# A change to a kernel

A Trainium2 kernel in raw Bass. Each change is traced through the code before it is run; then its result is given, and at the end why.

## The inputs

From the reference program:

~~~python
kernel_name = 'mk_decoder_preln_d1_seqx_r4_4fed4c'
~~~

The reference program's inputs, by name, type and shape:

~~~text
x: float32 [16, 128, 256]
ctx_1024: float32 [16, 128, 256]
L0_attn_mu0: float32 [256]
L0_attn_Wx0: float32 [160, 256]
L0_attn_Wx2: float32 [256, 160]
L0_attn_x_bias: float32 [5, 256]
L0_attn_rW: float32 [128, 256]
L0_attn_wA: float32 [64, 256]
L0_attn_wB: float32 [128, 64]
L0_attn_wb: float32 [128]
L0_attn_kW: float32 [128, 256]
L0_attn_vW: float32 [256, 256]
L0_attn_gA: float32 [64, 256]
L0_attn_gB: float32 [256, 64]
L0_attn_gb: float32 [256]
L0_attn_bonus: float32 [4, 32]
L0_attn_ln_g: float32 [256]
L0_attn_ln_b: float32 [256]
L0_attn_oW: float32 [256, 256]
L0_xattn_Wq: float32 [1024, 256]
L0_xattn_bq: float32 [1024]
L0_xattn_Wk: float32 [1024, 256]
L0_xattn_bk: float32 [1024]
L0_xattn_Wv: float32 [1024, 256]
L0_xattn_bv: float32 [1024]
L0_xattn_Wo: float32 [256, 1024]
L0_xattn_bo: float32 [256]
L0_ffn_router_prob: float32 [4, 512, 4]
L0_ffn_norm_w: float32 [256]
L0_ffn_norm_b: float32 [256]
L0_ffn_q_w: float32 [256, 256]
L0_ffn_q_b: float32 [256]
L0_ffn_k_w: float32 [256, 256]
L0_ffn_k_b: float32 [256]
L0_ffn_v_w: float32 [256, 256]
L0_ffn_v_b: float32 [256]
L0_ffn_o_w: float32 [256, 256]
L0_ffn_o_b: float32 [256]
~~~

## The kernel

This version passes the check below. Parts that the changes do not touch are left out, as marked.

~~~python
from contextlib import ExitStack
import concourse.bass as bass
from concourse import mybir
F32 = mybir.dt.float32
I32 = mybir.dt.int32
ALU = mybir.AluOpType
ACT = mybir.ActivationFunctionType
AX_X = mybir.AxisListType.X
P = 128
B = 16
D = 256
KT = D // P
# ... lines 13 to 15 left out
NMIX, PLR, GLR = 5, 32, 64
# ... lines 17 to 24 stand in the diff
PAIRS = 4
NG = SB * J // PAIRS
NE, NH_C = 4, 8
NTE = P // NE
DH_C = D // NH_C
WIDTH = [D >> e for e in range(NE)]
# ... lines 31 to 33 left out
        self.sem, self.lag, self.per = sem, lag, per
    def now(self, step, k=None):
        return (step - self.lag) * self.per + (self.per if k is None else k)
    def before(self, step):
        return (step - self.lag) * self.per
def decoder_layer(nc, a, out):
    ctx = ExitStack()
    with ctx:
        def sb(name, shape, dt=F32):
            return ctx.enter_context(nc.sbuf_tensor(name, shape, dt))
        def psum(name, shape):
            return ctx.enter_context(nc.psum_tensor(name, shape, F32))
        def sig(name, lag, per=1):
            return Signal(ctx.enter_context(nc.semaphore(name)), lag, per)
        w_x0 = sb("w_x0", [P, KT, NMIX * PLR])
        w_mix = sb("w_mix", [P, NMIX, D])
# ... lines 50 to 57 left out
        x_bias = sb("x_bias", [P, NMIX, KT])
        wb = sb("wb", [P, 1])
        bonus = sb("bonus", [P, 1])
        gb_bc = sb("gb_bc", [P, VD])
# ... lines 62 to 80 left out
        ob_valid = sb("ob_valid", [P, D])
# ... lines 82 to 90 stand in the diff
        a_xn = sb("a_xn", [P, D])
        a_xT = sb("a_xT", [P, KT, P + 1])
        delta = sb("delta", [P, KT, P])
        z0 = sb("z0", [P, KT, P])
        xx = sb("xx", [P, 2, P])
        mix = sb("mix", [P, NMIX, KT, P])
# ... lines 97 to 113 stand in the diff
        ctxT = sb("ctxT", [P, KT, P])
# ... lines 115 to 117 left out
        q_blk = sb("q_blk", [P, SB, J, PAR, H])
        k_st = sb("k_st", [P, SB, J, H])
# ... lines 120 to 141 left out
        pA = psum("pA", [P, 2, 512])
        pC = psum("pC", [P, 2, 512])
# ... lines 144 to 150 stand in the diff
        x_kept = sig("x_kept", A)
# ... lines 152 to 158 stand in the diff
        rk_ready = sig("rk_ready", A); v_ready = sig("v_ready", A)
# ... lines 160 to 170 stand in the diff
        ctx_loaded = sig("ctx_loaded", Bl, 16)
# ... lines 172 to 198 left out
        norm_a, norm_of_b, norm_c, norm_d, norm_o = (Norm(*x) for x in (
            ("norm_a", N, 3), ("norm_of_b", Bl, 3), ("norm_c", C, 3), ("norm_d", C, 4), ("norm_o", A, 4)))
        block = ctx.enter_context(nc.Block())
        def wait_apart(engine, *waits):
            waits = [(sem, value if isinstance(value, int) else engine.to_reg(value)) for sem, value in waits]
            engine.wait_ge(x_loaded.sem, 16)
            for sem, value in waits:
                engine.wait_ge(sem, value)
        def run(engine, body, computes=True):
            in_batch = lambda step: [lag <= step < B + lag for lag in (LAG_N, LAG_A, LAG_B, LAG_C)]
            for step in range(LAG_C + 1):
# ... lines 210 to 216 stand in the diff
                body(step, *in_batch(step))
            with engine.Fori(LAG_C + 1, B) as step:
# ... lines 219 to 238 left out
        weights_bc = [
# ... lines 240 to 250 left out
            (vb_bc[:], a["v_b"].to_broadcast([P, D])),
# ... lines 252 to 258 stand in the diff
            def load_weights():
                sp.wait_ge(zeroed.sem, 1)
                for dst, src in weights_a:
                    sp.dma_start(dst, src).then_inc(loaded_a.sem, 16)
                sp.wait_ge(zeroed_bc.sem, len(zero_fill_bc))
                for dst, src in weights_bc:
                    sp.dma_start(dst, src).then_inc(loaded_bc.sem, 16)
            def body(it, in_n, in_a, in_b, in_c):
                if in_b:
                    sp.wait_ge(kb_summed.sem, kb_summed.before(it))
                    sp.dma_start(ctxT[:], a["ctxT"][it - LAG_B].rearrange("(k p) t -> p k t", p=P)).then_inc(ctx_loaded.sem, 16)
                if in_n:
                    sp.wait_ge(a_normed.sem, a_normed.before(it))
# ... lines 272 to 289 left out
        def _(pool):
            for t in zero_fill:
                nc.gpsimd.memset(t if isinstance(t, bass.AP) else t[:], 0.0).then_inc(zeroed.sem, 1)
            pool.wait_ge(zeroed.sem, len(zero_fill))
            count = [0]
            def step_(ins):
                count[0] += 1
                ins.then_inc(made.sem, 1)
# ... lines 298 to 312 stand in the diff
                step_(nc.gpsimd.affine_select(out=m, in_=m, compare_op=ALU.is_ge, fill=0.0, base=0,
                                              pattern=[[-2 * s, n], [0, s]], channel_multiplier=1))
# ... lines 315 to 331 stand in the diff
                for r in range(NEWTON):
                    steps = ((n.t, n.y, n.y, ALU.mult), (n.t, n.t, n.v, ALU.mult),
                             (n.t, three_halves, n.t, ALU.subtract), (n.y, n.y, n.t, ALU.mult))
                    for k, (o, p0, p1, op) in enumerate(steps):
# ... lines 336 to 338 left out
            def body(it, in_n, in_a, in_b, in_c):
# ... lines 340 to 346 left out
                if in_a:
                    pool.wait_ge(edec_ready.sem, edec_ready.before(it))
                    wait_apart(pool, (c_parts.sem, c_parts.now(it)))
                    for l, src, c in ((1, c_ex, 1), (1, c_ex, 3), (0, c_rest, 1), (0, c_ex, 2)):
                        nc.gpsimd.tensor_copy(decay[:, l, c * CHUNK:(c + 1) * CHUNK],
                                              src[:, c * CHUNK:(c + 1) * CHUNK]).then_inc(decay_pool.sem, 1)
                if in_a:
                    last_mix = slice(NMIX - 1, NMIX)
                    pool.wait_ge(mix_ready.sem, mix_ready.now(it))
                    pool.wait_ge(delta_ready.sem, delta_ready.now(it))
                    nc.gpsimd.tensor_tensor(ud[:, last_mix], mix[:, last_mix], delta[:].unsqueeze(1), ALU.mult).then_inc(ud_last.sem, 1)
                    pool.wait_ge(ud_last.sem, ud_last.now(it))
                    pool.wait_ge(v_summed.sem, v_summed.before(it))
# ... lines 360 to 368 stand in the diff
                    pool.wait_ge(k_moved.sem, k_moved.now(it))
                    nc.gpsimd.tensor_tensor(k_st[:], k_st[:], bk[:].unsqueeze(1).unsqueeze(1).to_broadcast([P, SB, J, H]),
                                            ALU.add).then_inc(kb_ready.sem, 1)
                if in_a:
                    nc.gpsimd.tensor_tensor(f_k[:, 2:NL], edec[:, 2:NL], kT[:].unsqueeze(1).to_broadcast([P, NL - 2, P]),
                                            ALU.mult).then_inc(fk_ready.sem, 1)
# ... lines 375 to 397 left out
        def _(pe):
            mm = nc.tensor.matmul
# ... lines 400 to 403 left out
            def project(out_, lhs, rhs, n=KT):
                for k in range(n):
                    last = mm(out_, lhs(k), rhs(k), start=(k == 0), stop=(k == n - 1))
                return last
            def b_project(bank, w, rhs, c0, c1):
# ... lines 409 to 424 stand in the diff
                    s, jh = g // 2, g % 2
                    last = mm(pB[:, 1, g * 64:(g + 1) * 64], q_blk[:, s, jh * PAIRS:(jh + 1) * PAIRS, :, :],
                              k_st[:, s, jh * PAIRS:(jh + 1) * PAIRS, :], start=True, stop=True)
# ... lines 428 to 440 left out
            def body(it, in_n, in_a, in_b, in_c):
# ... lines 442 to 449 left out
                if in_a:
                    pe.wait_ge(z0_ready.sem, z0_ready.now(it))
                    project(pA[:, 1, 0:P], lambda k: w_x0[:, k, 0:P], lambda k: z0[:, k, :])
                    project(pA[0:PLR, 1, P:2 * P], lambda k: w_x0[:, k, P:P + PLR], lambda k: z0[:, k, :])\
                        .then_inc(xx_summed.sem, 1)
                if in_b:
# ... lines 456 to 463 stand in the diff
                    if not isinstance(it, int) or it > LAG_C:
                        pe.wait_ge(ocT_ready.sem, ocT_ready.before(it))
                    turn(pC[:, 1, :], b_xn, b_turned)
# ... lines 467 to 475 stand in the diff
                    b_project(1, w_kb, ctx_of, 4, 8).then_inc(kb_summed.sem, 1)
                if in_a:
                    pe.wait_ge(w1_ready.sem, w1_ready.now(it))
                    mm(pA[:, 1, 3 * P:4 * P], w_wgb[0:GLR, 0:KD], wg[0:GLR, :], start=True, stop=True)\
# ... lines 480 to 510 left out
                if in_a:
                    pe.wait_ge(g1_ready.sem, g1_ready.now(it))
                    pe.wait_ge(v_ready.sem, v_ready.now(it))
# ... lines 514 to 531 stand in the diff
                    pe.wait_ge(vc_ready.sem, vc_ready.now(it))
                    for m in range(KT):
# ... lines 534 to 551 stand in the diff
                    pe.wait_ge(vg_moved.sem, vg_moved.now(it))
                    b_values(0, NG).then_inc(ob_summed.sem, 1)
                if in_c:
                    pe.wait_ge(sc_exp.sem, sc_exp.now(it))
                    for h in range(NH_C):
                        last = nc.tensor.transpose(pC[:, h // 4, (h % 4) * P:(h % 4 + 1) * P], c_e[:, h, :], ident[:])
# ... lines 558 to 584 left out
        def _(act):
            go = nc.scalar.activation
            def valid(dst, src, scale, bias):
                for k in range(KT):
                    e0 = 0
                    while e0 < NE and WIDTH[e0] > k * P:
                        rows = min(P, WIDTH[e0] - k * P)
# ... lines 592 to 598 left out
                        else:
                            last = go(dst[0:rows, k, cols], psl, ACT.Identity, scale=scale[0:rows, k:k + 1],
                                      bias=bias[0:rows, k:k + 1])
                        e0 = e1
                return last
            def k_spread(it):
                act.wait_ge(kb_summed.sem, kb_summed.now(it))
                act.wait_ge(s_summed.sem, s_summed.before(it))
                for hh in range(2):
                    for par in range(PAR):
                        src = pB[hh * DH:(hh + 1) * DH, 1, :].rearrange("p (c r q g) -> p g r q c", c=H // 2, r=PAIRS, q=PAR)
# ... lines 610 to 622 stand in the diff
                if in_a:
                    act.wait_ge(a_turned.sem, a_turned.now(it))
# ... lines 625 to 627 left out
                    go(a_xT[:, :, 1:P + 1], pA[:, 0, 0:2 * P].rearrange("p (k t) -> p k t", k=KT), ACT.Copy)\
                        .then_inc(a_xT_ready.sem, 1)
# ... lines 630 to 637 stand in the diff
                    go(b_xT[:], pC[:, 1, 0:2 * P].rearrange("p (k t) -> p k t", k=KT), ACT.Copy)\
                        .then_inc(b_xT_ready.sem, 1)
                    act.wait_ge(vb_summed.sem, vb_summed.now(it))
# ... lines 641 to 647 stand in the diff
                    act.wait_ge(x1_ready.sem, x1_ready.before(it))
                    act.wait_ge(x_loaded.sem, x_loaded.before(it))
                    go(x_keep[:], x_in[:], ACT.Copy).then_inc(x_kept.sem, 1)
                    act.wait_ge(w_summed.sem, w_summed.now(it))
                    act.wait_ge(c_parts.sem, c_parts.before(it))
                    go(nw[:], pA[:, 1, 3 * P:4 * P], ACT.Exp, bias=wb[:, 0:1]).then_inc(w_exp.sem, 1)
                if in_b:
                    k_spread(it)
                if in_c:
                    act.wait_ge(c_turned.sem, c_turned.now(it))
# ... lines 658 to 670 stand in the diff
                    act.wait_ge(fq_ready.sem, fq_ready.before(it))
# ... lines 672 to 678 stand in the diff
                    act.wait_ge(qk_summed.sem, qk_summed.now(it))
                    for m in range(KT):
                        go(q_c[:, m, :], pC[:, 1, m * P:(m + 1) * P], ACT.Identity,
                           bias=qb_c[:, m:m + 1]).then_inc(qc_ready.sem, 1)
                    for m in range(KT):
                        for h in range(4):
                            rows = slice(h * DH_C, (h + 1) * DH_C)
                            last = go(k_blk[rows, m, h, :], pC[rows, 1, 256 + m * P:256 + (m + 1) * P], ACT.Identity,
                                      bias=kb_c[rows, m:m + 1])
                    last.then_inc(kc_ready.sem, 1)
                if in_a:
                    act.wait_ge(g_ready.sem, g_ready.now(it))
                    act.wait_ge(g_times.sem, g_times.before(it))
                    go(g_t[:], g_a[:], ACT.Tanh, scale=0.5).then_inc(g_tanh.sem, 1)
                if in_b:
                    act.wait_ge(s_summed.sem, s_summed.now(it))
                    act.wait_ge(s_shift.sem, s_shift.before(it))
                    for pair in range(PAIRS):
                        rows = slice(pair * 32, (pair + 1) * 32)
                        last = go(s_d[rows, :, :],
# ... lines 699 to 704 stand in the diff
                    go(s_e[:], s_sh[:], ACT.Exp).then_inc(s_exp.sem, 1)
                if in_c:
                    act.wait_ge(sc_nmax.sem, sc_nmax.now(it))
                    act.wait_ge(sc_recip.sem, sc_recip.before(it))
                    for h in range(NH_C):
                        last = go(c_e[:, h, :], pC[:, h // 4, (h % 4) * P:(h % 4 + 1) * P], ACT.Exp,
                                  scale=float(D) ** -0.5, bias=c_nm[:, h:h + 1], accum_out=c_sum[:, h:h + 1])
# ... lines 712 to 729 left out
        def _(dve):
# ... lines 731 to 733 left out
            def statistics(it, norms):
                for n, src in norms:
                    v.bn_stats(n.st[:], src[:]).then_inc(n.stats.sem, 1)
                for n, src in norms:
                    wait_apart(dve, (n.stats.sem, n.stats.now(it)))
                    v.bn_aggr(n.mv[:], n.st[:]).then_inc(n.aggr.sem, 1)
                for n, src in norms:
                    dve.wait_ge(n.aggr.sem, n.aggr.now(it))
                    v.tensor_scalar(n.v[:], n.mv[:, 1:2], EPS, 0.5, ALU.add, ALU.mult).then_inc(n.var_eps.sem, 1)
                for n, src in norms:
                    dve.wait_ge(n.var_eps.sem, n.var_eps.now(it))
                    v.tensor_scalar(n.bits[:], n.v[:].bitcast(I32), 1, None, ALU.logical_shift_right).then_inc(n.halved.sem, 1)
                for n, src in norms:
                    dve.wait_ge(n.halved.sem, n.halved.now(it))
                    v.tensor_scalar(n.y[:].bitcast(I32), n.bits[:], -1.0, RSQRT_BITS, ALU.mult, ALU.add).then_inc(n.guessed.sem, 1)
# ... lines 749 to 762 left out
            def normalise(it, src, dst, n, normed):
                dve.wait_ge(n.newton.sem, n.newton.now(it))
                v.tensor_scalar(dst[:], src[:], n.mv[:, 0:1], n.y[:, 0:1], ALU.subtract, ALU.mult).then_inc(normed.sem, 1)
            def q_spread(it, half):
                dve.wait_ge(qb_summed.sem, qb_summed.now(it, half + 1))
                c0, c1 = half * H // 4, (half + 1) * H // 4
                for hh in range(2):
                    rows = slice(hh * DH, (hh + 1) * DH)
                    for par in range(PAR):
                        src = pB[rows, 0, c0 * P:c1 * P].rearrange("p (c s q j) -> p s q j c", c=H // 4, s=SB, q=PAR)[:, :, par]
                        dst = q_blk[par * DH:(par + 1) * DH, :, :, par, 2 * c0 + hh:2 * c1:2]
                        bias = bq[rows, c0:c1].unsqueeze(1).unsqueeze(1).to_broadcast([DH, SB, J, H // 4])
                        last = v.tensor_tensor(dst, src, bias, ALU.add)
                last.then_inc(qb_ready.sem, 1)
            def shifted_mixes(it, r, i0, n):
                dve.wait_ge(mix_ready.sem, mix_ready.now(it, r + 1))
                d_b = delta[:].unsqueeze(1).to_broadcast([P, n, KT, P])
                v.tensor_tensor(ud[:, i0:i0 + n], mix[:, i0:i0 + n], d_b, ALU.mult).then_inc(ud_ready.sem, 1)
# ... lines 781 to 795 stand in the diff
                    dve.wait_ge(ud_last.sem, ud_last.before(it))
                    v.tensor_tensor(delta[:], a_xT[:, :, 0:P], a_xT[:, :, 1:P + 1], ALU.subtract).then_inc(delta_ready.sem, 1)
                    dve.wait_ge(delta_ready.sem, delta_ready.now(it))
                    dve.wait_ge(xx_summed.sem, xx_summed.before(it))
                    for k in range(KT):
                        v.scalar_tensor_tensor(z0[:, k, :], delta[:, k, :], mu0[:, k:k + 1], a_xT[:, k, 1:P + 1],
                                               ALU.mult, ALU.add).then_inc(z0_ready.sem, 1)
# ... lines 803 to 834 left out
                if in_a:
# ... lines 836 to 844 left out
                    for l in range(2, NL):
# ... lines 846 to 848 left out
                        ref = view(c_in[:])[:, :, 0, s - 1:s].to_broadcast([P, n, s])
                        v.tensor_tensor(view(decay[:, l, :])[:, :, 1, :], view(c_ex[:])[:, :, 1, :], ref, ALU.subtract)
                        v.tensor_tensor(view(decay[:, l, :])[:, :, 0, :], ref, view(c_in[:])[:, :, 0, :], ALU.subtract)\
                            .then_inc(decay_dve.sem, 2 if l > 2 else 1)
                if in_b:
# ... lines 854 to 859 stand in the diff
                        n = P // (2 * s)
# ... lines 861 to 868 stand in the diff
                    dve.wait_ge(edec_ready.sem, edec_ready.now(it))
                    for l in range(2, NL):
                        s = HALVES[l]
                        n = P // (2 * s)
# ... lines 873 to 894 stand in the diff
                    dve.wait_ge(s_max.sem, s_max.now(it))
# ... lines 896 to 902 stand in the diff
                    v.reduce_max(c_mx[:], pC[:].rearrange("p b (h k) -> p (b h) k", k=P), AX_X).then_inc(sc_max.sem, 1)
# ... lines 904 to 910 stand in the diff
# ... lines 911 to 914 left out
                    v.tensor_tensor(s_rm[:], s_r[:].unsqueeze(2).to_broadcast([P, NG, PAR]),
                                    par_mask[:].unsqueeze(1).to_broadcast([P, NG, PAR]), ALU.mult).then_inc(s_scale.sem, 1)
# ... lines 917 to 926 stand in the diff
                    for pair in range(PAIRS):
                        rows = slice(pair * 32, (pair + 1) * 32)
                        last = v.transpose(p_T[rows, :, pair, :, :].rearrange("p g a h -> p g (a h)"),
# ... lines 930 to 944 stand in the diff
# ... lines 945 to 947 left out
# ... lines 948 to 953 stand in the diff
# ... lines 954 to 957 left out
# ... lines 958 to 964 stand in the diff
                    dve.wait_ge(o_scaled.sem, o_scaled.now(it))
                    dve.wait_ge(o_turned.sem, o_turned.before(it))
                    v.tensor_tensor(o_f[:], o_g[:], gate_b[:], ALU.add).then_inc(o_final.sem, 1)
# ... lines 968 to 979 left out
                if in_c:
                    dve.wait_ge(yc_summed.sem, yc_summed.now(it))
                    dve.wait_ge(res_begun.sem, res_begun.now(it))
                    for e in range(NE):
                        rows = slice(e * NTE, (e + 1) * NTE)
# ... lines 985 to 995 left out
    row = lambda t: con(t.reshape(1, -1))
# ... lines 997 to 1022 left out
~~~

## The check

Each version is built for the chip and then run in the instruction-level simulator with its race detector on. The run must end, and the outputs must be finite and agree with the reference within bounds. A version can fail by a data race, a semaphore race, a deadlock, NaN or inf, wrong values, a read of memory that it has not written, or a refusal by the build. The simulator fills memory that was never written with NaN and refuses most reads of bytes that still belong to an earlier tile.

## Change 1, to the kernel above

~~~diff
--- before.py
+++ after.py
@@ -17,8 +17,9 @@
 KD, VD, NH_A = 128, 256, 4
 DK_A, DV_A = KD // NH_A, VD // NH_A
 CHUNK = 32
-HALVES = [64, 32, 16, 8, 4, 2, 1]
+HALVES = [64, 32, 16, 8, 4, 2]
 NL = len(HALVES)
+NCOPY = 2
 H, DH = 16, 64
 HD = H * DH
 SB, PAR, J = 8, 2, 8
@@ -82,9 +83,11 @@
         ident = sb("ident", [P, P])
         zeros = sb("zeros", [P, P])
         three_halves = sb("three_halves", [P, 1])
-        level_mask = sb("level_mask", [P, NL, NH_A, P // 2], I32)
-        head_ones = sb("head_ones", [P, NH_A])
+        level_mask = sb("level_mask", [P, NL - NCOPY, NH_A, P // 2], I32)
+        near_mask = sb("near_mask", [P, NH_A, P], I32)
+        ub_q = sb("ub_q", [P, P]); ub_k = sb("ub_k", [P, P])
         par_mask = sb("par_mask", [P, PAR])
+        slot_mask = sb("slot_mask", [P, 2])
         chunk_keep = sb("chunk_keep", [P, P])
         x_in = sb("x_in", [P, D])
         x_keep = sb("x_keep", [P, D])
@@ -97,17 +100,16 @@
         ud = sb("ud", [P, NMIX, KT, P])
         xv = sb("xv", [P, NMIX, KT, P])
         wg = sb("wg", [P, P])
-        qT = sb("qT", [P, P]); kT = sb("kT", [P, P])
+        kT = sb("kT", [P, P])
         v_a = sb("v_a", [P, VD])
         g_a = sb("g_a", [P, VD]); g_t = sb("g_t", [P, VD]); g_gt = sb("g_gt", [P, VD])
         gate = sb("gate", [P, VD]); gate_g = sb("gate_g", [P, VD]); gate_b = sb("gate_b", [P, VD])
         nw = sb("nw", [P, P]); c_in = sb("c_in", [P, P]); c_ex = sb("c_ex", [P, P]); c_rest = sb("c_rest", [P, P])
         decay = sb("decay", [P, NL, P]); edec = sb("edec", [P, NL, P])
-        q_blkA = sb("q_blkA", [P, NH_A, P])
-        f_q = sb("f_q", [P, NL, NH_A, P // 2]); f_k = sb("f_k", [P, NL, P])
-        quk = sb("quk", [P, P]); dterm = sb("dterm", [P, NH_A])
+        q_blkA = sb("q_blkA", [P, 2, P])
+        f_q = sb("f_q", [P, NL, 2, P // 2]); f_k = sb("f_k", [P, NL, P])
+        n_q = sb("n_q", [P, 2, P]); n_k = sb("n_k", [P, P])
         attT = sb("attT", [P, NH_A, P])
-        dv = sb("dv", [P, VD]); o_a = sb("o_a", [P, VD])
         o_n = sb("o_n", [P, VD]); o_g = sb("o_g", [P, VD]); o_f = sb("o_f", [P, VD])
         o_T = sb("o_T", [P, KT, P])
         x1 = sb("x1", [P, D])
@@ -144,7 +146,7 @@
         pB = psum("pB", [P, 2, 1024])
         loaded_a = sig("loaded_a", 0); loaded_bc = sig("loaded_bc", 0); ln_halved = sig("ln_halved", 0)
         zeroed = sig("zeroed", 0); zeroed_bc = sig("zeroed_bc", 0); made = sig("made", 0)
-        MADE = 7 + NL * (3 + NH_A) + PAR * (3 + PAIRS)
+        MADE = 6 + (NL - NCOPY) * (3 + NH_A) + 3 + NH_A + PAR * (3 + PAIRS) + 2 * (3 + 2)
         N, A, Bl, C = LAG_N, LAG_A, LAG_B, LAG_C
         x_loaded = sig("x_loaded", N, 16)
         a_normed = sig("a_normed", N)
@@ -152,7 +154,7 @@
         a_turned = sig("a_turned", A); a_xT_ready = sig("a_xT_ready", A)
         delta_ready = sig("delta_ready", A); z0_ready = sig("z0_ready", A, 2)
         xx_summed = sig("xx_summed", A); xx_ready = sig("xx_ready", A, 2)
-        mix_summed = sig("mix_summed", A, 3); mix_ready = sig("mix_ready", A, 3)
+        mix_summed = sig("mix_summed", A, 2); mix_ready = sig("mix_ready", A, 3)
         ud_ready = sig("ud_ready", A, 2); xv_ready = sig("xv_ready", A, 2); ud_last = sig("ud_last", A); xv_last = sig("xv_last", A)
         rk_summed = sig("rk_summed", A); v_summed = sig("v_summed", A); w1_summed = sig("w1_summed", A); w1_ready = sig("w1_ready", A); g1_ready = sig("g1_ready", A)
         w_summed = sig("w_summed", A); g_summed = sig("g_summed", A)
@@ -160,11 +162,10 @@
         w_exp = sig("w_exp", A); g_ready = sig("g_ready", A); g_tanh = sig("g_tanh", A); g_times = sig("g_times", A)
         gate_ready = sig("gate_ready", A); gates_ready = sig("gates_ready", A, 2)
         c_in_ready = sig("c_in_ready", A); c_parts = sig("c_parts", A, 2)
-        decay_dve = sig("decay_dve", A, 12); decay_pool = sig("decay_pool", A, 4)
-        edec_ready = sig("edec_ready", A); fq_ready = sig("fq_ready", A, NL); fk_ready = sig("fk_ready", A, 2)
-        quk_ready = sig("quk_ready", A); att_summed = sig("att_summed", A, 4); att_kept = sig("att_kept", A, NL)
-        dterm_ready = sig("dterm_ready", A); dv_ready = sig("dv_ready", A)
-        oa_summed = sig("oa_summed", A); oa_ready = sig("oa_ready", A)
+        decay_dve = sig("decay_dve", A, 10); decay_pool = sig("decay_pool", A, 4)
+        edec_ready = sig("edec_ready", A); fq_ready = sig("fq_ready", A, 1 + NL); fk_ready = sig("fk_ready", A, 3)
+        att_summed = sig("att_summed", A, 2); att_copied = sig("att_copied", A); att_kept = sig("att_kept", A, 1 + NL - NCOPY)
+        oa_summed = sig("oa_summed", A)
         o_normed = sig("o_normed", A)
         o_scaled = sig("o_scaled", A); o_final = sig("o_final", A); o_turned = sig("o_turned", A); oT_ready = sig("oT_ready", A)
         ya_summed = sig("ya_summed", A); x1_ready = sig("x1_ready", A)
@@ -210,7 +211,7 @@
                 if step == LAG_A and computes:
                     engine.wait_ge(loaded_a.sem, 16 * len(weights_a))
                     engine.wait_ge(made.sem, MADE)
-                    engine.wait_ge(ln_halved.sem, 2)
+                    engine.wait_ge(ln_halved.sem, 4)
                 if step == LAG_B and computes:
                     engine.wait_ge(loaded_bc.sem, 16 * len(weights_bc))
                     engine.wait_ge(zeroed_bc.sem, len(zero_fill_bc))
@@ -252,7 +253,7 @@
         ]
         weights_bc += [(ob_valid[e * NTE:(e + 1) * NTE, 0:WIDTH[e]], a["o_b"][:, 0:WIDTH[e]].to_broadcast([NTE, WIDTH[e]]))
                        for e in range(NE)]
-        zero_fill = [w_mix[:, 0:NMIX - 1, :], ident, a_xT, zeros, head_ones, par_mask, attT, q_blkA]
+        zero_fill = [w_mix[:, 0:NMIX - 1, :], ident, a_xT, zeros, par_mask, slot_mask, attT]
         zero_fill_bc = [ob_valid, q_blk, p_T, c_xT, k_blk, c_oT]
         @block.sync
         def _(sp):
@@ -298,15 +299,13 @@
                 pool.wait_ge(made.sem, count[0])
             step_(nc.gpsimd.affine_select(out=ident[:], in_=ident[:], compare_op=ALU.not_equal, fill=1.0, base=0,
                                           pattern=[[-1, P]], channel_multiplier=1))
-            step_(nc.gpsimd.memset(head_ones[:], 1.0))
-            step_(nc.gpsimd.affine_select(out=head_ones[:], in_=head_ones[:], compare_op=ALU.is_ge, fill=0.0, base=0,
-                                          pattern=[[-DK_A, NH_A]], channel_multiplier=1))
-            step_(nc.gpsimd.affine_select(out=head_ones[:], in_=head_ones[:], compare_op=ALU.is_ge, fill=0.0,
-                                          base=DK_A - 1, pattern=[[DK_A, NH_A]], channel_multiplier=-1))
+            step_(nc.gpsimd.memset(ub_q[:], 1.0))
+            step_(nc.gpsimd.memset(ub_k[:], 1.0))
             step_(nc.gpsimd.memset(three_halves[:], 1.5))
             step_(nc.gpsimd.memset(chunk_keep[:], 1.0))
             step_(nc.gpsimd.memset(chunk_keep[:].rearrange("p (c t) -> p c t", t=CHUNK)[:, :, 0:1], 0.0))
-            for l, s in enumerate(HALVES):
+            for l in range(NCOPY, NL):
+                s = HALVES[l]
                 m = zeros[:, 0:P // 2].rearrange("p (b r) -> p b r", r=s)
                 n = P // (2 * s)
                 step_(nc.gpsimd.memset(zeros[:, 0:P // 2], 1.0))
@@ -315,17 +314,25 @@
                 step_(nc.gpsimd.affine_select(out=m, in_=m, compare_op=ALU.is_ge, fill=0.0, base=s - 1,
                                               pattern=[[2 * s, n], [0, s]], channel_multiplier=-1))
                 for h in range(NH_A):
-                    step_(nc.gpsimd.tensor_copy(level_mask[:, l, h, :], zeros[:, 0:P // 2]))
-            for par in range(PAR):
-                m = zeros[:, 0:PAIRS]
+                    step_(nc.gpsimd.tensor_copy(level_mask[:, l - NCOPY, h, :], zeros[:, 0:P // 2]))
+            pairs_of = zeros[:].rearrange("p (b r) -> p b r", r=2)
+            step_(nc.gpsimd.memset(zeros[:], 1.0))
+            step_(nc.gpsimd.affine_select(out=pairs_of, in_=pairs_of, compare_op=ALU.is_ge, fill=0.0, base=0,
+                                          pattern=[[-2, P // 2], [0, 2]], channel_multiplier=1))
+            step_(nc.gpsimd.affine_select(out=zeros[:], in_=zeros[:], compare_op=ALU.is_ge, fill=0.0, base=0,
+                                          pattern=[[1, P]], channel_multiplier=-1))
+            for h in range(NH_A):
+                step_(nc.gpsimd.tensor_copy(near_mask[:, h, :], zeros[:]))
+            for mask, u, width in ((par_mask, 0, H), (par_mask, 1, H), (slot_mask, 0, DK_A), (slot_mask, 1, DK_A)):
+                n = P // (2 * width)
+                m = zeros[:, 0:n]
                 step_(nc.gpsimd.memset(m, 1.0))
-                step_(nc.gpsimd.affine_select(out=m, in_=m, compare_op=ALU.is_ge, fill=0.0, base=-par * H,
-                                              pattern=[[-PAR * H, PAIRS]], channel_multiplier=1))
-                step_(nc.gpsimd.affine_select(out=m, in_=m, compare_op=ALU.is_ge, fill=0.0, base=par * H + H - 1,
-                                              pattern=[[PAR * H, PAIRS]], channel_multiplier=-1))
-                for pair in range(PAIRS):
-                    step_(nc.gpsimd.tensor_tensor(par_mask[:, par:par + 1], par_mask[:, par:par + 1],
-                                                  m[:, pair:pair + 1], ALU.add))
+                step_(nc.gpsimd.affine_select(out=m, in_=m, compare_op=ALU.is_ge, fill=0.0, base=-u * width,
+                                              pattern=[[-2 * width, n]], channel_multiplier=1))
+                step_(nc.gpsimd.affine_select(out=m, in_=m, compare_op=ALU.is_ge, fill=0.0, base=u * width + width - 1,
+                                              pattern=[[2 * width, n]], channel_multiplier=-1))
+                for b in range(n):
+                    step_(nc.gpsimd.tensor_tensor(mask[:, u:u + 1], mask[:, u:u + 1], m[:, b:b + 1], ALU.add))
             assert count[0] == MADE
             def rstd_of(it, n):
                 pool.wait_ge(n.guessed.sem, n.guessed.now(it))
@@ -360,9 +367,10 @@
                     nc.gpsimd.tensor_tensor(xv[:, last_mix], ud[:, last_mix], a_xT[:, :, 1:P + 1].unsqueeze(1), ALU.add)\
                         .then_inc(xv_last.sem, 1)
                 if in_a:
-                    pool.wait_ge(edec_ready.sem, edec_ready.now(it))
                     pool.wait_ge(rk_ready.sem, rk_ready.now(it))
                     pool.wait_ge(att_summed.sem, att_summed.before(it))
+                    nc.gpsimd.tensor_tensor(n_k[:], kT[:], ub_k[:], ALU.mult).then_inc(fk_ready.sem, 1)
+                    pool.wait_ge(edec_ready.sem, edec_ready.now(it))
                     nc.gpsimd.tensor_tensor(f_k[:, 0:2], edec[:, 0:2], kT[:].unsqueeze(1).to_broadcast([P, 2, P]),
                                             ALU.mult).then_inc(fk_ready.sem, 1)
                 if in_b:
@@ -409,16 +417,24 @@
                 for c in range(c0, c1):
                     last = project(pB[:, bank, c * P:(c + 1) * P], lambda k: w[:, k, c * P:(c + 1) * P], rhs)
                 return last
-            def mixes(r, bank, which):
-                for n, i in enumerate(which):
-                    for k in range(KT):
-                        rows, t = (slice(0, P), 0) if i < NMIX - 1 else (slice(0, PLR), 1)
-                        last = mm(pA[:, bank, (n * KT + k) * P:(n * KT + k + 1) * P], w_mix[rows, i, k * P:(k + 1) * P],
-                                  xx[rows, t, :], start=True, stop=True)
+            def mixes(which):
+                for k in range(KT):
+                    for i in which:
+                        u, n = (i // 2, i % 2) if i < NMIX - 1 else (0, 0)
+                        rows = slice(u * 64, (u + 1) * 64) if i < NMIX - 1 else slice(0, PLR)
+                        last = mm(pA[:, u, (n * KT + k) * P:(n * KT + k + 1) * P], w_mix[rows, i, k * P:(k + 1) * P],
+                                  xx[rows, i // (NMIX - 1), :], start=True, stop=True)
                 last.then_inc(mix_summed.sem, 1)
-            def levels(bank, which):
+            def near():
+                for u in range(2):
+                    rows = slice(u * 64, (u + 1) * 64)
+                    last = mm(pA[:, u, 0:256], n_k[rows, :], n_q[rows, :, :], start=True, stop=True)
+                return last
+            def levels(at, which):
                 for n, l in enumerate(which):
-                    last = mm(pA[:, bank, n * 256:(n + 1) * 256], f_k[:, l, :], f_q[:, l, :, :], start=True, stop=True)
+                    for u in range(2):
+                        rows = slice(u * 64, (u + 1) * 64)
+                        last = mm(pA[:, u, at + n * P:at + (n + 1) * P], f_k[rows, l, :], f_q[rows, l, :, :], start=True, stop=True)
                 return last
             def b_scores(g0, g1):
                 for g in range(g0, g1):
@@ -456,8 +472,7 @@
                     mm(pB[:, 0, 512:1024], ctx_of(0), w_vb[:, 0, 512:1024], start=True, stop=False)
                 if in_a:
                     pe.wait_ge(xx_ready.sem, xx_ready.now(it))
-                    mixes(0, 0, (0, 1))
-                    mixes(1, 1, (2, 3))
+                    mixes((0, 2, 1, 3))
                 if in_b:
                     mm(pB[:, 0, 512:1024], ctx_of(1), w_vb[:, 1, 512:1024], start=False, stop=True).then_inc(vb_summed.sem, 1)
                     pe.wait_ge(b_normed.sem, b_normed.now(it))
@@ -467,9 +482,8 @@
                     pe.wait_ge(x2_ready.sem, x2_ready.before(it))
                     b_project(1, w_kb, ctx_of, 0, 4)
                 if in_a:
-                    pe.wait_ge(mix_ready.sem, mix_ready.now(it, 1))
-                    mixes(2, 0, (4,))
                     pe.wait_ge(mix_ready.sem, mix_ready.now(it, 2))
+                    mixes((4,))
                     pe.wait_ge(xv_ready.sem, xv_ready.now(it, 1))
                     project(pA[0:GLR, 1, 2 * P:3 * P], lambda k: w_wa[:, k, :], lambda k: xv[:, 1, k, :]).then_inc(w1_summed.sem, 1)
                 if in_b:
@@ -514,18 +528,15 @@
                     mm(pA[:, 1, VD:2 * VD], wg[GLR:P, :], w_wgb[GLR:P, :], start=True, stop=True)\
                         .then_inc(g_summed.sem, 1)
                     pe.wait_ge(rk_ready.sem, rk_ready.now(it))
-                    pe.wait_ge(fk_ready.sem, fk_ready.now(it, 1))
-                    pe.wait_ge(fq_ready.sem, fq_ready.now(it, 2))
-                    levels(0, (0, 1)).then_inc(att_summed.sem, 1)
+                    pe.wait_ge(g_ready.sem, g_ready.now(it))
+                    pe.wait_ge(fk_ready.sem, fk_ready.now(it, 2))
+                    pe.wait_ge(fq_ready.sem, fq_ready.now(it, 1 + NCOPY))
+                    near()
+                    levels(256, (0, 1)).then_inc(att_summed.sem, 1)
                 if in_b:
                     pe.wait_ge(kb_ready.sem, kb_ready.now(it))
                     pe.wait_ge(qb_ready.sem, qb_ready.now(it))
                     b_scores(0, NG).then_inc(s_summed.sem, 1)
-                if in_a:
-                    pe.wait_ge(g_ready.sem, g_ready.now(it))
-                    pe.wait_ge(fk_ready.sem, fk_ready.now(it))
-                    pe.wait_ge(fq_ready.sem, fq_ready.now(it, 4))
-                    levels(1, (2, 3)).then_inc(att_summed.sem, 1)
                 if in_c:
                     pe.wait_ge(qc_ready.sem, qc_ready.now(it))
                     pe.wait_ge(kc_ready.sem, kc_ready.now(it))
@@ -534,18 +545,17 @@
                         last = mm(pC[:, m, :], q_c[:, m, :], k_blk[:, m, :, :], start=True, stop=True)
                     last.then_inc(sc_summed.sem, 1)
                 if in_a:
+                    pe.wait_ge(fk_ready.sem, fk_ready.now(it))
                     pe.wait_ge(fq_ready.sem, fq_ready.now(it))
-                    pe.wait_ge(att_kept.sem, att_kept.now(it, 2))
-                    levels(0, (4, 5)).then_inc(att_summed.sem, 1)
-                    pe.wait_ge(att_kept.sem, att_kept.now(it, 4))
-                    pe.wait_ge(quk_ready.sem, quk_ready.now(it))
-                    levels(1, (6,))
-                    mm(pA[:, 1, 256:256 + NH_A], quk[:], head_ones[:], start=True, stop=True).then_inc(att_summed.sem, 1)
+                    pe.wait_ge(att_kept.sem, att_kept.now(it, 1))
+                    levels(0, (2, 3, 4, 5)).then_inc(att_summed.sem, 1)
                 if in_a:
                     pe.wait_ge(att_kept.sem, att_kept.now(it))
                     for h in range(NH_A):
-                        last = mm(pA[:, 0, h * DV_A:(h + 1) * DV_A], attT[:, h, :], v_a[:, h * DV_A:(h + 1) * DV_A],
-                                  start=True, stop=True)
+                        for half in range(2):
+                            rows = slice(half * 64, (half + 1) * 64)
+                            last = mm(pA[rows, 0, h * DV_A:(h + 1) * DV_A], attT[:, h, rows], v_a[:, h * DV_A:(h + 1) * DV_A],
+                                      start=True, stop=True)
                     last.then_inc(oa_summed.sem, 1)
                 if in_b:
                     pe.wait_ge(p_turned.sem, p_turned.now(it))
@@ -610,13 +620,14 @@
                         dst = k_st[par * DH:(par + 1) * DH].rearrange("p s (j r) h -> p (s j) r h", r=PAIRS)
                         last = go(dst[:, :, :, hh::2], src[:, :, :, par], ACT.Copy)
                 last.then_inc(k_moved.sem, 1)
-            def mix_out(it, r, bank, which):
-                act.wait_ge(mix_summed.sem, mix_summed.now(it, r + 1))
+            def mix_out(it, r, which):
+                act.wait_ge(mix_summed.sem, mix_summed.now(it, r))
                 act.wait_ge(ud_ready.sem, ud_ready.before(it))
                 act.wait_ge(ud_last.sem, ud_last.before(it))
-                for n, i in enumerate(which):
+                for i in which:
                     for k in range(KT):
-                        last = go(mix[:, i, k, :], pA[:, bank, (n * KT + k) * P:(n * KT + k + 1) * P], ACT.Identity,
+                        u, n = (i // 2, i % 2) if i < NMIX - 1 else (0, 0)
+                        last = go(mix[:, i, k, :], pA[:, u, (n * KT + k) * P:(n * KT + k + 1) * P], ACT.Identity,
                                   bias=x_bias[:, i, k:k + 1])
                 last.then_inc(mix_ready.sem, 1)
             def body(it, in_n, in_a, in_b, in_c):
@@ -630,8 +641,8 @@
                     act.wait_ge(xx_summed.sem, xx_summed.now(it))
                     go(xx[:, 0, :], pA[:, 1, 0:P], ACT.Tanh).then_inc(xx_ready.sem, 1)
                     go(xx[0:PLR, 1, :], pA[0:PLR, 1, P:2 * P], ACT.Tanh).then_inc(xx_ready.sem, 1)
-                    mix_out(it, 0, 0, (0, 1))
-                    mix_out(it, 1, 1, (2, 3))
+                    mix_out(it, 1, (0, 1))
+                    mix_out(it, 1, (2, 3))
                 if in_b:
                     act.wait_ge(b_turned.sem, b_turned.now(it))
                     act.wait_ge(qb_summed.sem, qb_summed.before(it))
@@ -641,7 +652,7 @@
                     act.wait_ge(vb_ready.sem, vb_ready.before(it))
                     go(v_raw[:], pB[:, 0, :], ACT.Copy).then_inc(v_out.sem, 1)
                 if in_a:
-                    mix_out(it, 2, 0, (4,))
+                    mix_out(it, 2, (4,))
                     act.wait_ge(w1_summed.sem, w1_summed.now(it))
                     act.wait_ge(g_summed.sem, g_summed.before(it))
                     go(wg[0:GLR, :], pA[0:GLR, 1, 2 * P:3 * P], ACT.Tanh).then_inc(w1_ready.sem, 1)
@@ -658,13 +669,10 @@
                     valid(c_xT, pC[:, 0, :], norm_w, norm_b).then_inc(c_xT_ready.sem, 1)
                 if in_a:
                     act.wait_ge(rk_summed.sem, rk_summed.now(it))
-                    act.wait_ge(quk_ready.sem, quk_ready.before(it))
                     act.wait_ge(fq_ready.sem, fq_ready.before(it))
                     act.wait_ge(fk_ready.sem, fk_ready.before(it))
-                    go(qT[:], pA[:, 0, 0:P], ACT.Copy)
-                    for h in range(NH_A):
-                        rows = slice(h * DK_A, (h + 1) * DK_A)
-                        go(q_blkA[rows, h, :], pA[rows, 0, 0:P], ACT.Copy)
+                    for slot in range(2):
+                        go(q_blkA[:, slot, :], pA[:, 0, 0:P], ACT.Identity, scale=slot_mask[:, slot:slot + 1])
                     go(kT[:], pA[:, 0, P:2 * P], ACT.Copy).then_inc(rk_ready.sem, 1)
                     act.wait_ge(decay_dve.sem, decay_dve.now(it))
                     act.wait_ge(decay_pool.sem, decay_pool.now(it))
@@ -672,7 +680,6 @@
                     go(edec[:], decay[:], ACT.Exp, scale=-1.0).then_inc(edec_ready.sem, 1)
                     act.wait_ge(v_summed.sem, v_summed.now(it))
                     act.wait_ge(oa_summed.sem, oa_summed.before(it))
-                    act.wait_ge(dv_ready.sem, dv_ready.before(it))
                     go(v_a[:], pA[:, 1, 0:VD], ACT.Copy).then_inc(v_ready.sem, 1)
                     go(wg[GLR:P, :], pA[GLR:P, 1, 2 * P:3 * P], ACT.Tanh).then_inc(g1_ready.sem, 1)
                 if in_c:
@@ -699,6 +706,16 @@
                                   pB[rows, 1, :].rearrange("p (g q h) -> p g q h", q=PAIRS, h=H)[:, :, pair, :],
                                   ACT.Copy, scale=float(DH) ** -0.5)
                     last.then_inc(s_dense.sem, 1)
+                if in_a:
+                    act.wait_ge(att_summed.sem, att_summed.now(it, 1))
+                    act.wait_ge(oa_summed.sem, oa_summed.before(it))
+                    for l, rows in ((0, slice(0, 64)), (1, slice(0, 32)), (1, slice(64, 96))):
+                        s = HALVES[l]
+                        n = rows.start // (2 * s)
+                        src = pA[rows, :, 256 + l * P:256 + (l + 1) * P].rearrange("p u (a t) -> p u a t", a=2)[:, :, :, n * s:(n + 1) * s]
+                        dst = attT[rows, :, (2 * n + 1) * s:(2 * n + 2) * s].rearrange("p (u a) t -> p u a t", u=2)
+                        last = go(dst, src, ACT.Copy)
+                    last.then_inc(att_copied.sem, 1)
                 if in_b:
                     act.wait_ge(s_shift.sem, s_shift.now(it))
                     act.wait_ge(p_masked.sem, p_masked.before(it))
@@ -781,15 +798,20 @@
                 x_b = a_xT[:, :, 1:P + 1].unsqueeze(1).to_broadcast([P, n, KT, P])
                 dve.wait_ge(ud_ready.sem, ud_ready.now(it, r + 1))
                 v.tensor_tensor(xv[:, i0:i0 + n], ud[:, i0:i0 + n], x_b, ALU.add).then_inc(xv_ready.sem, 1)
+            def keep_near(it):
+                dve.wait_ge(att_copied.sem, att_copied.now(it))
+                v.copy_predicated(attT[:].rearrange("p (u a) t -> p u a t", u=2), near_mask[:].rearrange("p (u a) t -> p u a t", u=2),
+                                  pA[:, :, 0:256].rearrange("p u (a t) -> p u a t", a=2)).then_inc(att_kept.sem, 1)
             def keep(it, which):
                 for l in which:
                     s = HALVES[l]
-                    if l:
-                        wait_apart(dve, (att_kept.sem, att_kept.now(it, l)))
-                    heads = lambda t: t.rearrange("p h (n s) -> p h n s", s=s)
-                    upper = attT[:].rearrange("p h (n u s) -> p h n u s", u=2, s=s)[:, :, :, 1, :]
-                    src = pA[:, (l // 2) % 2, (l % 2) * 256:(l % 2 + 1) * 256].rearrange("p (h n s) -> p h n s", h=NH_A, s=s)
-                    v.copy_predicated(upper, heads(level_mask[:, l, :, :]), src).then_inc(att_kept.sem, 1)
+                    wait_apart(dve, (att_kept.sem, att_kept.now(it, l - NCOPY + 1)))
+                    for u in range(2):
+                        heads = lambda t: t.rearrange("p h (n s) -> p h n s", s=s)
+                        upper = attT[:, 2 * u:2 * u + 2].rearrange("p h (n u s) -> p h n u s", u=2, s=s)[:, :, :, 1, :]
+                        src = pA[:, u, (l - NCOPY) * P:(l - NCOPY + 1) * P].rearrange("p (h n s) -> p h n s", h=2, s=s)
+                        last = v.copy_predicated(upper, heads(level_mask[:, l - NCOPY, 2 * u:2 * u + 2, :]), src)
+                    last.then_inc(att_kept.sem, 1)
             def body(it, in_n, in_a, in_b, in_c):
                 if in_a:
                     dve.wait_ge(a_xT_ready.sem, a_xT_ready.now(it))
@@ -854,6 +876,9 @@
                     dve.wait_ge(s_summed.sem, s_summed.before(it))
                     q_spread(it, 0)
                 if in_a:
+                    dve.wait_ge(rk_ready.sem, rk_ready.now(it))
+                    dve.wait_ge(att_summed.sem, att_summed.before(it))
+                    v.tensor_tensor(n_q[:], q_blkA[:], ub_q[:].unsqueeze(1).to_broadcast([P, 2, P]), ALU.mult).then_inc(fq_ready.sem, 1)
                     dve.wait_ge(edec_ready.sem, edec_ready.now(it))
                     for l in range(0, 2):
                         s = HALVES[l]
@@ -861,8 +886,12 @@
                         upper = lambda t: t.rearrange("p h (n u s) -> p h n u s", u=2, s=s)[:, :, :, 1, :]
                         e_b = edec[:, l, :].rearrange("p (n u s) -> p n u s", u=2, s=s)[:, :, 1, :]
                         v.tensor_tensor(f_q[:, l, :, :].rearrange("p h (n s) -> p h n s", s=s),
-                                        e_b.unsqueeze(1).to_broadcast([P, NH_A, n, s]), upper(q_blkA[:]), ALU.mult)\
+                                        e_b.unsqueeze(1).to_broadcast([P, 2, n, s]), upper(q_blkA[:]), ALU.mult)\
                             .then_inc(fq_ready.sem, 1)
+                if in_a:
+                    dve.wait_ge(g_summed.sem, g_summed.now(it))
+                    dve.wait_ge(gate_ready.sem, gate_ready.before(it))
+                    v.tensor_tensor(g_a[:], pA[:, 1, VD:2 * VD], gb_bc[:], ALU.add).then_inc(g_ready.sem, 1)
                 if in_b:
                     q_spread(it, 1)
                 if in_a:
@@ -873,22 +902,15 @@
                         upper = lambda t: t.rearrange("p h (n u s) -> p h n u s", u=2, s=s)[:, :, :, 1, :]
                         e_b = edec[:, l, :].rearrange("p (n u s) -> p n u s", u=2, s=s)[:, :, 1, :]
                         v.tensor_tensor(f_q[:, l, :, :].rearrange("p h (n s) -> p h n s", s=s),
-                                        e_b.unsqueeze(1).to_broadcast([P, NH_A, n, s]), upper(q_blkA[:]), ALU.mult)\
+                                        e_b.unsqueeze(1).to_broadcast([P, 2, n, s]), upper(q_blkA[:]), ALU.mult)\
                             .then_inc(fq_ready.sem, 1)
-                if in_a:
-                    dve.wait_ge(g_summed.sem, g_summed.now(it))
-                    dve.wait_ge(gate_ready.sem, gate_ready.before(it))
-                    v.tensor_tensor(g_a[:], pA[:, 1, VD:2 * VD], gb_bc[:], ALU.add).then_inc(g_ready.sem, 1)
                 if in_c:
                     dve.wait_ge(vc_summed.sem, vc_summed.now(it))
                     dve.wait_ge(oc_summed.sem, oc_summed.before(it))
                     v.tensor_tensor(v_c[:], pC[:, 0, 256:512], vb_bc[:], ALU.add).then_inc(vc_ready.sem, 1)
                 if in_a:
-                    dve.wait_ge(rk_ready.sem, rk_ready.now(it))
-                    dve.wait_ge(att_summed.sem, att_summed.before(it))
-                    v.scalar_tensor_tensor(quk[:], qT[:], bonus[:, 0:1], kT[:], ALU.mult, ALU.mult).then_inc(quk_ready.sem, 1)
                     wait_apart(dve, (att_summed.sem, att_summed.now(it, 1)), (oa_summed.sem, oa_summed.before(it)))
-                    keep(it, (0, 1))
+                    keep_near(it)
                 if in_b:
                     dve.wait_ge(s_dense.sem, s_dense.now(it))
                     v.reduce_max(s_mx[:], s_d[:], AX_X).then_inc(s_max.sem, 1)
@@ -896,7 +918,7 @@
                     v.tensor_tensor(s_sh[:], s_d[:], s_mx[:].unsqueeze(2).to_broadcast([P, NG, H]), ALU.subtract)\
                         .then_inc(s_shift.sem, 1)
                 if in_a:
-                    wait_apart(dve, (att_summed.sem, att_summed.now(it, 2)))
+                    wait_apart(dve, (att_summed.sem, att_summed.now(it)))
                     keep(it, (2, 3))
                 if in_c:
                     dve.wait_ge(sc_summed.sem, sc_summed.now(it))
@@ -904,7 +926,6 @@
                     dve.wait_ge(sc_max.sem, sc_max.now(it))
                     v.tensor_scalar(c_nm[:], c_mx[:], -float(D) ** -0.5, None, ALU.mult).then_inc(sc_nmax.sem, 1)
                 if in_a:
-                    wait_apart(dve, (att_summed.sem, att_summed.now(it, 3)))
                     keep(it, (4, 5))
                 if in_b:
                     dve.wait_ge(s_exp.sem, s_exp.now(it))
@@ -917,10 +938,6 @@
                     dve.wait_ge(s_scale.sem, s_scale.now(it))
                     v.tensor_tensor(p_m[:], s_e[:].unsqueeze(2).to_broadcast([P, NG, PAR, H]),
                                     s_rm[:].unsqueeze(3).to_broadcast([P, NG, PAR, H]), ALU.mult).then_inc(p_masked.sem, 1)
-                if in_a:
-                    wait_apart(dve, (att_summed.sem, att_summed.now(it, 4)))
-                    keep(it, (6,))
-                    v.tensor_copy(dterm[:], pA[:, 1, 256:256 + NH_A]).then_inc(dterm_ready.sem, 1)
                 if in_b:
                     dve.wait_ge(p_masked.sem, p_masked.now(it))
                     dve.wait_ge(ob_summed.sem, ob_summed.before(it))
@@ -930,15 +947,8 @@
                                            p_m[rows].rearrange("p g a h -> p g (a h)"))
                     last.then_inc(p_turned.sem, 1)
                 if in_a:
-                    dve.wait_ge(dterm_ready.sem, dterm_ready.now(it))
-                    dve.wait_ge(v_ready.sem, v_ready.now(it))
-                    v.tensor_tensor(dv[:].rearrange("p (h d) -> p h d", h=NH_A), v_a[:].rearrange("p (h d) -> p h d", h=NH_A),
-                                    dterm[:].unsqueeze(2).to_broadcast([P, NH_A, DV_A]), ALU.mult).then_inc(dv_ready.sem, 1)
                     dve.wait_ge(oa_summed.sem, oa_summed.now(it))
-                    dve.wait_ge(dv_ready.sem, dv_ready.now(it))
-                    v.tensor_tensor(o_a[:], pA[:, 0, 0:VD], dv[:], ALU.add).then_inc(oa_ready.sem, 1)
-                    dve.wait_ge(oa_ready.sem, oa_ready.now(it))
-                    statistics(it, [(norm_o, o_a)])
+                    statistics(it, [(norm_o, pA[:, 0, 0:VD])])
                 if in_n:
                     dve.wait_ge(x_loaded.sem, x_loaded.now(it))
                     statistics(it, [(norm_a, x_in)])
@@ -948,6 +958,9 @@
                     normalise(it, x_in, a_xn, norm_a, a_normed)
                 if isinstance(it, int) and it == LAG_N:
                     dve.wait_ge(loaded_a.sem, 16 * len(weights_a))
+                    dve.wait_ge(made.sem, 3)
+                    for t, odd in ((ub_q, 0), (ub_k, 1)):
+                        v.tensor_copy(t[:, odd::2], bonus[:, 0:1].to_broadcast([P, P // 2])).then_inc(ln_halved.sem, 1)
                     for t in (lng_half, lnb_half):
                         v.tensor_scalar(t[:], t[:], 0.5, None, ALU.mult).then_inc(ln_halved.sem, 1)
                 if in_c:
@@ -958,7 +971,7 @@
                     v.tensor_tensor(c_o[:], pC[:, 0, 0:D].rearrange("p (h d) -> p h d", d=DH_C),
                                     c_r[:].unsqueeze(2).to_broadcast([P, NH_C, DH_C]), ALU.mult).then_inc(oc_ready.sem, 1)
                 if in_a:
-                    normalise(it, o_a, o_n, norm_o, o_normed)
+                    normalise(it, pA[:, 0, 0:VD], o_n, norm_o, o_normed)
                     dve.wait_ge(o_normed.sem, o_normed.now(it))
                     dve.wait_ge(gates_ready.sem, gates_ready.now(it))
                     v.tensor_tensor(o_g[:], o_n[:], gate_g[:], ALU.mult).then_inc(o_scaled.sem, 1)
~~~

### Trace

1. Hunks in order.
- Constants: `HALVES` loses level s=1, so NL = 6; `NCOPY` = 2.
- Tiles: `level_mask` shrinks to 4 levels. New are `near_mask`, `ub_q`, `ub_k`, `slot_mask`, `n_q`, `n_k`. `q_blkA` and `f_q` hold 2 slots.
- Signals: `MADE` is new; per-step counts are `mix_summed` 2, `decay_dve` 10, `fq_ready` 7, `fk_ready` 3, `att_summed` 2, `att_kept` 5, `att_copied` 1; the `ln_halved` wait goes to 4.
- `zero_fill` drops `q_blkA` and `head_ones`, adds `slot_mask`.
- Pool: builds the new masks and writes `n_k`.
- PE: `mixes`, `near` and `levels` use 64-row halves, half u into `pA` bank u; the value matmul splits its output rows.
- ACT: `mix_out` reindexed, `q_blkA` through `slot_mask`, levels 0 and 1 copied into `attT`.
- DVE: `keep_near`, new `keep`, `n_q`, `g_a` moved earlier, the `dv`/`o_a` path removed, `norm_o` reads `pA[:, 0, 0:VD]`, `ub_*` filled from `bonus`.

2. Counts.
- `MADE` = 6 + 4·7 + 7 + 2·7 + 2·5 = 65. Pool issues ident, `ub_q`, `ub_k`, `three_halves` and two `chunk_keep` steps (6), 4 levels × 7, near 7, par 2 × (3+4) with n = 128/32 = 4, slot 2 × (3+2) with n = 2. The sum is 65.
- `decay_dve`: l = 2..5 give 1+2+2+2 = 7; the old l = 2..6 gave 9 of 12, leaving 3 elsewhere; 7+3 = 10.
- `fq_ready` 1+2+4 = 7, `fk_ready` 1+1+1 = 3, `att_kept` 1+4 = 5, `ln_halved` 2+2 = 4. Every constant agrees.

3. First writes. `q_blkA` is written whole by the two `slot` activations. `slot_mask` is zeroed, then summed. `made >= 3` covers ident, `ub_q`, `ub_k`, since `step_` waits after each increment. `bonus` is read after `loaded_a`; engines wait `ln_halved` 4 at LAG_A. `attT` stays zero-filled, and the places never written stay zero.

4. `mixes((0, 2, 1, 3))`. k = 0: i=0 bank 0 cols 0:128 rows 0:64; i=2 bank 1 cols 0:128 rows 64:128; i=1 bank 0 cols 256:384; i=3 bank 1 cols 256:384. Row tile 0 goes to bank 0 and row tile 64 to bank 1, so the two row tiles use different banks, as the Trainium skill's "PSUM — Partial Sum Buffer" requires. Mix i occupies `xx` rows 32i:32i+32, which lies inside half i//2. The loading of `w_mix` is in lines left out. `mixes((4,))` overwrites bank 0 cols 0:256 after `mix_ready.now(it, 2)`, which follows both ACT reads. The `w1` projection into bank 1 stands behind the same wait.

5. `near()` and `levels(256, (0, 1))` write both banks, cols 0:512. Are earlier readers done? Bank 0 (q, k): `rk_ready.now` rides on the last ACT copy. Bank 1: `v_ready.now` (cols 0:256) and `g1_ready.now` (cols 256:384) are waited just above. Bank 1 cols 256:512: `pe.wait_ge(g_ready.sem, g_ready.now(it))`, now hoisted. The `g_summed` matmul (rows 64:128, bank 1) is finished by then, since `g_ready` depends on it.

6. Can the hoisted wait close a cycle? DVE order: `n_q`, `f_q` l = 0,1 (`fq_ready` 3), then `g_a` waiting `g_summed.now`. PE issues `g_summed` before waiting `g_ready`, and needs `g1_ready`, which ACT raises after `edec_ready`; `decay_dve` comes earlier in DVE. `q_spread(it, 0)` precedes it and needs `qb_summed`, whose position is in lines left out; in the old code PE's `fq_ready.now(it, 2)` wait at the same point already depended on that `q_spread`, so no new edge arises. Pool raises `fk_ready` 1 and 2 after `rk_ready` and `edec_ready`. No cycle here.

7. ACT copy block. It sits after `s_dense` and waits `att_summed` 1, which PE raises before `b_scores`. DVE `keep_near` waits `att_copied`; ACT's next wait, `s_shift.now`, comes after the copy, and DVE raises `s_shift` after `keep_near`. The order is consistent. Indices: l=0, s=64, n=0: rows 0:64, cols 64:128. l=1 rows 0:32, n=0: source 0:32, destination 32:64. Rows 64:96, n=1: source 32:64, destination 96:128. Each block is keys in the lower half against queries in the upper half. Head = 2u + a: partitions 64u + 32a carry head 2u + a, and `slot_mask` column a is one on partitions 32a:32a+32 and 64+32a:96+32a. The mapping matches `(u a)`.

8. `attT` and PSUM ordering. `keep_near` names the whole of `attT` and follows ACT by `att_copied`. `levels(0, (2, 3, 4, 5))` overwrites cols 0:512 after `att_kept.now(it, 1)`, which follows both the ACT reads and the near read. `keep`: l=2 waits 1, l=3 waits 2, l=4 waits 3, l=5 waits 4; the count ends at 5, and PE waits 5 before the value matmuls. The two `u` copies write different heads. First A trip: `before` gives 0; last trip (16th): `att_kept` runs 75 to 80. ACT waits `oa_summed.before` before rewriting `attT`.

9. `n_q`, `n_k`, `kT`, `q_blkA`. Writers wait `rk_ready.now` and `att_summed.before`; ACT rewrites `q_blkA` and `kT` after `fq_ready.before` and `fk_ready.before`. `fk_ready` comes from Pool alone; the wait for 2 is met by the `n_k` and `f_k[:, 0:2]` increments in that queue.

10. Values. `near_mask[p, t]`: p − 2·(t//2) ≥ 0 and t − p ≥ 0, so p = t, or p even with t = p+1. `ub_q` is `bonus` on even tokens, `ub_k` on odd tokens. Even diagonal: bonus·1; odd diagonal: 1·bonus; key even with query odd: 1·1. The old level s=1 had decay `c_ex[odd] − c_in[even]` = 0 and `ref − c_in[even]` = 0, factor 1. The old `dterm·v` equals the diagonal term. The arithmetic is preserved.

11. Longer life of `pA[:, 0, 0:VD]`. `statistics` and `normalise` now read PSUM late in step `it`. In the old code the last read raised `oa_ready`, before `a_normed` of the same step. Who writes cols 0:256 of bank 0 next? DVE order: `normalise(a_xn)` raises `a_normed`, and only later `normalise(it, pA[:, 0, 0:VD], ...)` runs. A PE wait on `a_normed` alone would therefore let the turn overwrite bank 0 under that read. PE, however, has the `o_turned` and `ya_summed` work of step `it`, which needs `o_final`, itself behind `o_normed` and `o_scaled`. ACT copies `x_in` to `x_keep` with `x1_ready.before`. Whether PE's o-turn precedes the next a-turn lies in lines 442–449 and 558–584, left out. `o_turned` has lag A, and DVE waits `o_turned.before(it)` when writing `o_f`, which fits a turn inside the same step, before the next body.

12. Legality. `bn_stats` and `tensor_scalar` take one PSUM tensor input; `copy_predicated` takes one, with SBUF operands starting at partition 0. Output rows 64:128 of bank 0 form a column tile of the same row tile, which the PSUM page permits in one bank. `near` uses N = 256, `levels` N = 128. The two-bank reads step 512 elements within the tensor's row. SBUF: `near_mask`, `ub_*`, `n_*` add 4.5 KiB, while `level_mask`, `f_q`, `q_blkA` and the removed tiles free more.

13. Weighing. Counts, first writes, waits and values close on printed lines. The riskiest new accesses are the two-bank overwrite by `levels(0, (2, 3, 4, 5))`, closed by `pe.wait_ge(att_kept.sem, att_kept.now(it, 1))`, and the late PSUM read in `normalise`, which `o_final` orders ahead of PE's turn of `o_f`. No fault is shown by the printed lines; a race on bank 0 remains the possible one. The version is expected to pass.

Verdict before the run: it passes the check (chance of passing: 66 in 100).

### Result

The version passed the check. It also gave the right result on a Trainium2 chip.

## Why change 1 passed

A near version failed with a data race:

~~~text
PsumBankConflict: PSUM bank conflict (core 0): PE WRITE(pA) and the earlier PE WRITE(pA) both use PSUM bank 0, partitions 0-31, and nothing orders them: the earlier instruction is PE instruction #7 and engine PE is only synchronized with PE instructions through #6. PSUM collision: two Tensor Engine matmuls from different row tiles (stationary operands at SBUF partitions 0 and 64, tiling mode 32x128) write the same PSUM bank quadrant (partitions 0-127 and 0-127) without ordering. The PE array runs different row tiles of one tiling mode concurrently; on trn2 this is NRT error 1004 (PSUM_COLLISION) at 4 or more fp32 columns per matmul and silently wrong sums at 1-2 columns.
[cut]
~~~

From that version to this one (the hunks that bear on the fault; one other is left out):

~~~diff
--- before.py
+++ after.py
@@ -254,9 +254,10 @@
         weights_bc += [(ob_valid[e * NTE:(e + 1) * NTE, 0:WIDTH[e]], a["o_b"][:, 0:WIDTH[e]].to_broadcast([NTE, WIDTH[e]]))
                        for e in range(NE)]
-        zero_fill = [ident, a_xT, zeros, par_mask, slot_mask, attT]
+        zero_fill = [w_mix[:, 0:NMIX - 1, :], ident, a_xT, zeros, par_mask, slot_mask, attT]
         zero_fill_bc = [ob_valid, q_blk, p_T, c_xT, k_blk, c_oT]
         @block.sync
         def _(sp):
             def load_weights():
+                sp.wait_ge(zeroed.sem, 1)
                 for dst, src in weights_a:
                     sp.dma_start(dst, src).then_inc(loaded_a.sem, 16)
@@ -420,8 +421,8 @@
                 for k in range(KT):
                     for i in which:
-                        r = i % (NMIX - 1)
-                        t, c = i // (NMIX - 1), (r // 2 * KT + k) * P
-                        rows = slice(r * PLR, (r + 1) * PLR)
-                        last = mm(pA[:, r % 2, c:c + P], w_mix[rows, i, k * P:(k + 1) * P], xx[rows, t, :], start=True, stop=True)
+                        u, n = (i // 2, i % 2) if i < NMIX - 1 else (0, 0)
+                        rows = slice(u * 64, (u + 1) * 64) if i < NMIX - 1 else slice(0, PLR)
+                        last = mm(pA[:, u, (n * KT + k) * P:(n * KT + k + 1) * P], w_mix[rows, i, k * P:(k + 1) * P],
+                                  xx[rows, i // (NMIX - 1), :], start=True, stop=True)
                 last.then_inc(mix_summed.sem, 1)
             def near():
@@ -626,6 +627,7 @@
                 for i in which:
                     for k in range(KT):
-                        c = (i % (NMIX - 1) // 2 * KT + k) * P
-                        last = go(mix[:, i, k, :], pA[:, i % (NMIX - 1) % 2, c:c + P], ACT.Identity, bias=x_bias[:, i, k:k + 1])
+                        u, n = (i // 2, i % 2) if i < NMIX - 1 else (0, 0)
+                        last = go(mix[:, i, k, :], pA[:, u, (n * KT + k) * P:(n * KT + k + 1) * P], ACT.Identity,
+                                  bias=x_bias[:, i, k:k + 1])
                 last.then_inc(mix_ready.sem, 1)
             def body(it, in_n, in_a, in_b, in_c):
~~~

The weakest place is the new splitting of matmuls into row tiles. The rule comes from the Trainium skill's "PSUM — Partial Sum Buffer": two TensorE writes from different row tiles of one tiling mode must not hit one bank quadrant unordered. The message agrees, including error 1004 at 4 or more columns.

In the near version, `rows = slice(r * PLR, (r + 1) * PLR)` gave four 32-row tiles, and `pA[:, r % 2, c:c + P]` gave them two banks. Mix 0 (partition 0) and mix 2 (partition 64) both wrote bank 0 on all 128 partitions, with no wait between them. That fits "partitions 0 and 64, tiling mode 32x128", so these two are likely the pair. Their columns, 0:128 and 256:384 at k = 0, are disjoint, which does not help.

Here one index picks both tile and bank: `slice(u * 64, (u + 1) * 64)` and `pA[:, u, ...]` with u = i // 2. `near` and `levels` follow the same pairing. A 64-row tile likely spans two mixes of 32 rows, so the unused rows of `w_mix` must be zero. `w_mix[:, 0:NMIX - 1, :]` stands first in `zero_fill`, and `sp.wait_ge(zeroed.sem, 1)` holds the weight loads behind it. `mix_out` reads with the same u and n.

The trace in hindsight. Step 1 is wrong in one small point: `MADE` is not new, as the diff removes an older `MADE` and only its formula changes. Step 4 decided it: "Row tile 0 goes to bank 0 and row tile 64 to bank 1". Step 13 ranked other accesses as riskier, and step 4 passed over the zero fill of `w_mix` that a 64-row contraction likely needs. Several steps rested on left-out lines: step 4 (the layout of `w_mix`), step 6 (the place of `qb_summed`), step 10 (`c_ex[odd]` − `c_in[even]` = 0), and steps 11 and 13 (PE's turn of `o_f` before the next turn into bank 0). The pass settles these for the simulator: no deadlock, no race on bank 0, values within bounds. The chip run also gave the right result.

To carry over. When a change splits matmuls into row tiles (operands sliced at different SBUF start partitions), list tile start against PSUM bank for each unordered matmul and check that no two tiles of one tiling mode write one bank quadrant, even in disjoint columns. Where a tile spans more rows than the operand fills, check that the spare weight rows are zeroed before the load.
